# A change to a kernel

A Trainium2 kernel in raw Bass. Each change is traced through the code before it is run; then its result is given, and at the end why.

## The inputs

From the reference program:

~~~python
kernel_name = 'mk_macaron_d1_jaxref_r4_fe6fb5'
~~~

The reference program's inputs, by name, type and shape:

~~~text
L0_attn_u: float32 [2, 1024, 512]
L0_attn_W_in: float32 [2320, 512]
L0_attn_conv_w: float32 [1280, 1, 4]
L0_attn_conv_b: float32 [1280]
L0_attn_dt_bias: float32 [16]
L0_attn_A_log: float32 [16]
L0_attn_D: float32 [16]
L0_attn_norm_w: float32 [1024]
L0_attn_W_out: float32 [512, 1024]
L0_ffn_W_router: float32 [512, 8]
L0_ffn_We_gate: float32 [8, 512, 352]
L0_ffn_We_up: float32 [8, 512, 352]
L0_ffn_We_down: float32 [8, 352, 512]
L0_ffn_Ws_gate: float32 [512, 704]
L0_ffn_Ws_up: float32 [512, 704]
L0_ffn_Ws_down: float32 [704, 512]
~~~

## The kernel

This version passes the check below. Parts that the changes do not touch are left out, as marked.

~~~python
import concourse.bass as bass
from concourse import mybir
P = 128
D = 512
KD = D // P
TOK = 2048
NT = TOK // P
NB = 4
TB = NT // NB
BATCH = 2
BPB = NB // BATCH
TPB = NT // BATCH
NE = 8
FE = 352
NS = 2
# ... lines 16 to 18 left out
SMALL = NE - 1
BIG = (SLOTS - SMALL) // 2
NTL = BIG + SMALL
SJ = NS * NB // 2
JOBS = SJ + SJ
SETS = NS + NTL + NS
RING = 3
# ... lines 26 to 29 left out
TILES = [(2 * BIG + t // 3, 1) if t % 3 == 2 else (2 * (t - t // 3), 2) for t in range(NTL)]
STEPS = [(j, a) for j, (_, count) in enumerate(TILES) for a in range(count)]
# ... lines 32 to 43 left out
NF = len(FCH)
FS = NS * FE
SH_W = [(128, 128, 128), (128, 128, 64)]
SH_AT = [[sum(sum(w) for w in SH_W[:s]) + sum(SH_W[s][:c]) for c in range(NF)] for s in range(NS)]
MIXED = (NS - 1, NF - 1)
SQUARES = KD * FE // P
assert SH_AT[-1][-1] + SH_W[-1][-1] == FS and 2 * SH_W[-1][-1] == P
def square(s, c, part, kc):
    col = 2 * (s * NF + c) + (0 if (s, c) == MIXED else part)
    at = col * KD + kc
    return at // SQUARES % 2, at // (2 * SQUARES), at % SQUARES * P
# ... lines 55 to 58 left out
NCH = 10
# ... lines 60 to 74 left out
HALVES = [(0, 0), (0, 1), (1, 0)]
LOG1P = [1.0 / (2 * k + 1) for k in range(1, 9)]
PLAN = ("ffn", "mixer", "ffn")
class Chain:
    def __init__(self, eng, sem):
        self.eng, self.sem, self.count = eng, sem, 0
    def mark(self, ins):
        ins.then_inc(self.sem, 1)
        self.count += 1
    def join(self):
        self.eng.wait_ge(self.sem, self.count)
# ... lines 86 to 92 stand in the diff
    F, R, B16, U32 = mybir.dt.float32, mybir.dt.float32r, mybir.dt.bfloat16, mybir.dt.uint32
    F16 = mybir.dt.float16
    ACT, ALU, AX = mybir.ActivationFunctionType, mybir.AluOpType, mybir.AxisListType
    def sb(name, shape, dt=F):
        return nc.alloc_sbuf_tensor(name, shape, dt)
# ... lines 98 to 134 left out
    cw = sb("cw", [P, NCH, TAPS + 1])
# ... lines 136 to 143 left out
    def placer(start):
        at = [(start + 63) // 64 * 64]
        def place(name, shape, dt=F):
            size = {F: 4, R: 4, U32: 4, B16: 2, F16: 2}[dt]
            for n in shape[1:]:
                size *= n
            t = nc.alloc_sbuf_tensor_at(name, shape, dt, offset=at[0])
            at[0] += (size + 63) // 64 * 64
# ... lines 152 to 154 left out
    g_lo, u_lo, d_lo = [None] * RING, [None] * RING, [None] * RING
    g_lo[0] = ff("g_lo0", [P, KD, FE], R)
    u_lo[0] = ff("u_lo0", [P, KD, FE], R)
    d_lo[0] = ff("d_lo0", [P, NF, D], R)
    for m in range(1, RING):
        g_lo[m] = ff(f"g_lo{m}", [P, KD, FE], R)
        u_lo[m] = ff(f"u_lo{m}", [P, KD, FE], R)
# ... lines 162 to 164 left out
    g_hi = ff("g_hi", [P, 2, KD, FE], R)
    u_hi = ff("u_hi", [P, 2, KD, FE], R)
    d_lo[2] = ff("d_lo2", [P, NF, D], R)
    d_hi[0] = ff("d_hi0", [P, NF, D], R)
    raw_at = [[nc.alloc_sbuf_tensor_at(f"{what}_raw{m}", t[m][:].shape, F, offset=t[m][:].tensor.manual_sbuf_range[0])
               for m in range(RING)] for what, t in (("g", g_lo), ("u", u_lo), ("d", d_lo))]
    def half_of(piece, h, s):
# ... lines 172 to 181 stand in the diff
    xs0 = ff("xs0", [P, 2, KD, D], R)
    xs1 = ff("xs1", [P, 2, KD, D], R)
    xs = [xs0, xs1]
    xn_at, xs0_at, xs1_at = (t[:].tensor.manual_sbuf_range[0] for t in (xn, xs0, xs1))
    r_a = ff("r_a", [P, NT, NE])
# ... lines 187 to 194 left out
    tmpT = [nc.alloc_sbuf_tensor_at(f"tmpT{at}_{a}", [P, KD, P], F, offset=at + a * D * 4) for at, tiles in spare
            for a in range(tiles)]
    x_raw = [nc.alloc_sbuf_tensor_at(f"x_raw{b}", [P, KD, D], F, offset=at + KD * D * 4)
             for b, at in enumerate((xs0_at, xs1_at))]
    r_in = nc.alloc_sbuf_tensor_at("r_in", [P, SLOTS, NE], F, offset=r_idx[:].tensor.manual_sbuf_range[0])
    r_hl_u = nc.alloc_sbuf_tensor_at("r_hl_u", [P, 2, TOPK * NT], U32, offset=r_cmp[:].tensor.manual_sbuf_range[0])
    r_out = nc.alloc_sbuf_tensor_at("r_out", [P, SLOTS, NE], F, offset=r_a[:].tensor.manual_sbuf_range[0])
# ... lines 202 to 207 left out
    xg = nc.alloc_sbuf_tensor_at("xg", [P, XG, D], F, offset=xn_at)
    yg01 = nc.alloc_sbuf_tensor_at("yg01", [P, 2, TOPK, D], F, offset=xn_at + 2 * KD * WD * 4)
    yg23 = nc.alloc_sbuf_tensor_at("yg23", [P, 2, TOPK, D], F, offset=xn_at + 2 * KD * WD * 4 + 6 * D * 4)
    yg = [yg01[:, 0], yg01[:, 1], yg23[:, 0], yg23[:, 1]]
    ys = nc.alloc_sbuf_tensor_at("ys", [P, 2, 2, D], F, offset=xs0_at)
    xgT = nc.alloc_sbuf_tensor_at("xgT", [P, 2, 2, KD, P], R, offset=xs0_at + 8 * D * 2)
    mx = placer(arena)
    NQ = TB * HEADS
    zs = mx("zs", [P, TB, DI])
    wo = mx("wo", [P, 2, KI, D], R)
    xc = mx("xc", [P, NCH, D])
# ... lines 219 to 227 left out
    d_e = mx("d_e", [P, NQ])
    d_z = mx("d_z", [P, NQ])
# ... lines 230 to 235 left out
    S = mx("S", [P, 2, DI])
# ... lines 237 to 263 left out
    bank = [nc.alloc_psum_tensor(f"bank{i}", [P, 512], F) for i in range(8)]
# ... lines 265 to 267 left out
    c_dve = sem("c_dve")
# ... lines 269 to 305 left out
    f_raw = [[sem(f"f_{what}raw{m}") for m in range(RING)] for what in "gud"]
    f_whi = [sem("f_ghi"), sem("f_uhi"), sem("f_dhi")]
    f_wlo = [sem("f_glo"), sem("f_ulo"), sem("f_dlo")]
# ... lines 309 to 312 left out
    f_hlo = sem("f_hlo")
# ... lines 314 to 344 left out
    m_dx = sem("m_dx")
    m_de = sem("m_de")
# ... lines 347 to 352 left out
    m_zp = sem("m_zp")
    m_z = sem("m_z")
# ... lines 355 to 388 left out
    LATE = {n: 2 * TB + a for a, n in enumerate((27, 29, 32, 34))}
# ... lines 390 to 393 left out
    assert [t for at in sorted(ROUTED_AT) for t in range(*ROUTED_AT[at])] == list(range(NT))
# ... lines 395 to 401 left out
    def wait_residual(eng, k):
        nf, nm = phase_counts(k)
# ... lines 404 to 406 left out
        elif k:
            eng.wait_ge(m_res, nm * NT)
    def turn_waits(eng, i):
        def after(s, n, each_turn, unit=1):
            if i * each_turn + n > 0:
                eng.wait_ge(s, (i * each_turn + n) * unit)
        return after
    def width(u):
        return WD if u == DT_UNIT else WU
    block = nc.Block()
    with block:
        @block.sync
        def _(sp):
            def load_x(b):
                sp.dma_start(X[:, b * TB:(b + 1) * TB, :], x[:, b * TB:(b + 1) * TB, :]).then_inc(s_x[b], 16)
            load_x(0)
            for dst, src in ((wr, w_router), (cw, conv), (hp, heads), (nw, norm_w)):
                sp.dma_start(dst[:], src).then_inc(s_const, 16)
            def ffn(k):
                nf, nm = phase_counts(k)
                def load_piece(piece, e, s):
                    ds = bass.ds(e, 1)
                    to, arrived = raw_at[piece][s % RING][:], f_raw[piece][s % RING]
                    if piece == 0:
# ... lines 431 to 446 stand in the diff
                            sp.wait_ge(f_gu, (nf * JOBS + (s + 1) * SJ // NS) * NF)
                        else:
                            sp.wait_ge(f_dn, (nf * 2 * SJ + (s + 1) * SJ // NS) * TB)
                    else:
                        sp.wait_ge((e_g, e_u, t_dn)[piece], nf * SLOTS + LAST[s - NS] + 1)
                def load(piece, s):
                    if s >= RING:
                        used(piece, s - RING)
                    if s < NS:
                        load_piece(piece, NE + s, s)
                    elif s >= NS + NTL:
                        load_piece(piece, NE + s - NS - NTL, s)
                    else:
                        first, count = TILES[s - NS]
                        at = first + count - 1
                        load_piece(piece, sp.value_load(slot_e[0:1, at:at + 1], min_val=0, max_val=NE - 1), s)
                for piece in range(3):
                    if k and piece < 2:
                        sp.wait_ge(m_yg, 2 * (nm * NT - 2 + piece))
                    elif k:
                        wait_residual(sp, k)
# ... lines 468 to 475 left out
                for b in range(NB):
                    sp.wait_ge(n_xn, nf * NT + (2 * TB if nm and b == 0 else (b + 1) * TB))
                    sp.dma_start(token_x[b * TB * P:(b + 1) * TB * P, :].rearrange("(a p) n -> p a n", p=P),
                                 xn[:, b * TB:(b + 1) * TB]).then_inc(d_xn, 16)
                for t in range(2 * TB):
                    sp.wait_ge(n_cp, nf * 2 * TB + t + 1)
                    at = slice(t % TB * P, (t % TB + 1) * P)
                    sp.dma_start(turned_x[t // TB, :, :, at], tmpT[t][:]).then_inc(b_out, 16)
                sp.wait_ge(n_slot, 2 * (nf + 1))
                sp.wait_ge(b_out, (nf + 1) * 2 * TB * 16)
                for j in range(NTL + NS):
                    for piece in range(3):
                        load(piece, NS + j)
                    if j == RING:
                        sp.wait_ge(f_gu, (nf * JOBS + SJ) * NF)
                        sp.dma_start(x_raw[1][:], turned_x[0]).then_inc(b_in[0], 16)
                sp.wait_ge(e_g, (nf + 1) * SLOTS)
                sp.wait_ge(e_u, (nf + 1) * SLOTS)
                sp.dma_start(x_raw[0][:], turned_x[1]).then_inc(b_in[1], 16)
            def mixer(k):
                nf, _ = phase_counts(k)
                sp.wait_ge(t_dn, nf * SLOTS)
                sp.wait_ge(t_tp, nf * SLOTS)
                sp.dma_start(zs[:], w_out.rearrange("a p k n -> p a (k n)")).then_inc(m_wo_raw, 16)
                for j in range(2):
                    sp.dma_start(w_raw[:, j, :, 0:WU], w_in[j, :, :, 0:WU]).then_inc(m_raw[j], 16)
                for w in range(2, NB * NWU):
                    sp.wait_ge(m_wlo, w - 1)
                    wide = width(ORDER[w % NWU])
                    sp.dma_start(w_raw[:, w % 2, :, 0:wide], w_in[ORDER[w % NWU], :, :, 0:wide]).then_inc(m_raw[w % 2], 16)
# ... lines 506 to 509 left out
            def store(first, tiles):
                sp.dma_start(out[:, first:first + tiles, :], X[:, first:first + tiles, :]).then_inc(s_out, 16)
            sp.wait_ge(f_acc, shared - SJ * TB)
            for b in range(2):
                sp.wait_ge(g_add, routed - TOPK * (NT - (b + 1) * TB))
                store(b * TB, TB)
            sp.wait_ge(g_add, routed)
            sp.wait_ge(f_acc, shared - TB)
            store((2 + SECOND[2]) * TB, TB)
            for a in range(TB):
                sp.wait_ge(f_acc, shared - TB + a + 1)
                store((2 + SECOND[3]) * TB + a, 1)
            sp.wait_ge(s_out, (3 + TB) * 16)
        @block.gpsimd
        def _(pool):
# ... lines 525 to 530 left out
            pool.memset(starts[:, 0:1], 0.0).then_inc(f_hlo, LO0)
# ... lines 532 to 544 left out
            def weights_of(g0, s, pieces=range(2)):
                for piece in pieces:
                    pool.wait_ge(f_whi[piece], g0 + s + 1)
                    pool.tensor_tensor(half_of(piece, 1, s), raw_at[piece][s % RING][:],
                                       half_of(piece, 0, s).bitcast(F), ALU.subtract)\
                        .then_inc(f_wlo[piece], 1)
# ... lines 551 to 554 left out
            def ffn(k):
# ... lines 556 to 566 left out
                def gather(n):
                    if n >= XG:
                        pool.wait_ge(t_tp, nf * SLOTS + n - XG + 1)
                    at = TILES[STEPS[n][0]][0] + STEPS[n][1]
# ... lines 571 to 600 left out
            def mixer(k):
                nf, _ = phase_counts(k)
                pool.wait_ge(m_whi, 1)
                pool.tensor_tensor(w_hl[:, 0, 1, :, 0:WU], w_raw[:, 0, :, 0:WU], w_hl[:, 0, 0, :, 0:WU].bitcast(F),
                                   ALU.subtract).then_inc(m_wlo, 1)
                for piece in range(2):
                    pool.wait_ge(m_wo_hi, piece + 1)
                    pool.tensor_tensor(wo[:, 1, 2 * piece:2 * piece + 2], zs[:, piece].rearrange("p (k n) -> p k n", k=2),
                                       wo[:, 0, 2 * piece:2 * piece + 2].bitcast(F), ALU.subtract).then_inc(m_wo_lo0, 1)
# ... lines 610 to 616 left out
                def turn(i):
                    after = turn_waits(pool, i)
                    def unit_lo(w):
                        after(m_whi, w + 1, BPB * NWU)
                        cols = slice(0, width(ORDER[w % NWU]))
                        pool.tensor_tensor(w_hl[:, w % 2, 1, :, cols], w_raw[:, w % 2, :, cols],
                                           w_hl[:, w % 2, 0, :, cols].bitcast(F), ALU.subtract).then_inc(m_wlo, 1)
                    def rms(n):
                        turn_rms(i, n)
                    for j in range(BPB):
# ... lines 627 to 638 left out
                        for q in range(TB):
# ... lines 640 to 651 left out
                            after(m_dec, j + 1, BPB)
# ... lines 653 to 666 left out
                            if q == TB - 1 and (i, j) != (BATCH - 1, BPB - 1):
# ... lines 668 to 672 left out
                            after(m_z, 8 * (j + 1) - (q < 2), 8 * BPB)
# ... lines 674 to 680 left out
                weights_of(nf * SETS, 0)
                turn_rms(BATCH - 1, TPB - 1)
            for k, what in enumerate(PLAN):
                (ffn if what == "ffn" else mixer)(k)
        @block.scalar
        def _(act):
            act.wait_ge(s_const, 4 * 16)
            own = Chain(act, c_act)
            own.step(act.activation(negA[:], hp[:, HEADS:2 * HEADS], ACT.Exp))
            act.activation(wr_hl[:, :, 0:NE], wr[:], ACT.Copy).then_inc(n_whi, 1)
# ... lines 691 to 703 stand in the diff
                    w = zs[:, c // 2, c % 2 * D:(c % 2 + 1) * D]
                    act.activation(w, w, ACT.Copy, scale=nw[:, c:c + 1]).then_inc(m_wo_n, 1)
            def first_hi(q):
                act.wait_ge(l_tp, q + 1)
                split_hi(xb[:, 0, :, q * P:(q + 1) * P], bank[4 + q][:].rearrange("p (c t) -> p c t", c=KD), l_hi)
            def ffn(k):
                nf, nm = phase_counts(k)
                g0, j0 = nf * SETS, nf * JOBS
                mixer_next = PLAN[k + 1:k + 2] == ("mixer",)
                weights = lambda piece, s: weights_of(nf, piece, s)
                def x_copy(t):
                    act.wait_ge(n_tp, nf * NT - nm * TB + t + 1)
                    if t < 2 * TB:
                        split_hi(xs[t // TB][:, 0, :, t % TB * P:(t % TB + 1) * P],
                                 bank[5 + t % 3][:].rearrange("p (c t) -> p c t", c=KD), b_hi)
                    else:
                        act.activation(tmpT[t - 2 * TB][:], bank[5 + t % 3][:].rearrange("p (c t) -> p c t", c=KD), ACT.Copy)\
                            .then_inc(n_cp, 1)
                def chunk(job, c, par, width, before, between=()):
                    s = (job - j0) // 2 % NS
                    fw = SH_W[s][c]
                    v = job * NF + c
                    act.wait_ge(f_gu, v + 1)
                    act.wait_ge(f_hlo, v - 1 + LO0)
                    rows = slice(P - fw, P) if (s, c) == MIXED else slice(0, fw)
                    act.activation(gate[0:fw, par, 0:width], bank[par][rows, 0:width], ACT.Silu).then_inc(f_silu, 1)
# ... lines 730 to 734 left out
                    split_hi(hT[0:fw, 0, c, 0:width], gate[0:fw, par, 0:width], f_hhi)
                def x_hi(t):
                    act.wait_ge(b_in[t // TB - 2], (nf + 1) * 16)
                    at = slice(t % TB * P, (t % TB + 1) * P)
                    split_hi(xs[(t // TB + 1) % 2][:, 0, :, at], x_raw[(t // TB + 1) % 2][:, :, at], b_hi)
                s0 = nf * SLOTS
                def row_hi(n, bk):
                    act.wait_ge(t_tp, s0 + n + 1)
                    split_hi(xgT[:, n % 2, 0], bank[bk][:].rearrange("p (c t) -> p c t", c=KD), t_hi)
                def hidden(n):
                    act.wait_ge(e_g, s0 + n + 1)
                    act.activation(gate[:, n % 2, 0:FE], bank[n % 2][:, 0:FE], ACT.Silu).then_inc(e_s, 1)
# ... lines 747 to 749 left out
                def result(n):
# ... lines 751 to 756 left out
                    act.activation(ys[:, q, a], bank[Y + n % 2][:], ACT.Copy).then_inc(t_y, 1)
# ... lines 758 to 768 left out
                for job in range(SJ):
# ... lines 770 to 778 left out
                    if job == 0:
                        act.wait_ge(n_sh, nf + 1)
                        act.activation(r_b[:], r_a[:], ACT.Exp).then_inc(n_ex, 1)
                row_hi(0, 0)
                act.wait_ge(f_hlo, (j0 + SJ) * NF + LO0)
# ... lines 784 to 816 left out
            def mixer(k):
# ... lines 818 to 824 left out
                def turn(i):
# ... lines 826 to 848 left out
                    def y_hi(n, halves=range(2)):
                        for half in halves:
                            after(m_F, 2 * n + half + 1, 2 * TPB)
                            after(m_out, n, TPB)
                            split_hi(yT[:, 0, 4 * half:4 * half + 4],
                                     bank[6 + half][:].rearrange("p (c t) -> p c t", c=4), m_yhi)
                    def clamp(n, g):
                        q = n % TB
                        if q == 0:
                            after(m_sums, n // TB + 1, BPB)
# ... lines 859 to 864 left out
                    def decay(n, g):
                        after(m_relu, HG * n + g + 1, HG * TPB)
                        act.activation(L[:, g * GH:(g + 1) * GH], L[:, g * GH:(g + 1) * GH], ACT.Exp, scale=-1.0)\
                            .then_inc(m_L, 1)
                    def z_out(j, u, half):
                        after(m_zp, j * 8 + (u - 5) * 2 + half + 1, 8 * BPB)
                        if u == DT_UNIT:
                            for q in (2 * half, 2 * half + 1):
                                ins = act.activation(zs[:, q, 0:WU], bank[DT_BANKS[q]][:, 0:WU], ACT.Silu)
                            ins.then_inc(m_z, 1)
                            return
                        place = 2 if (u, half) == (NWU - 1, 1) else 6 + half
                        act.activation(zs[:, 2 * half:2 * half + 2, (u - 5) * WU:(u - 4) * WU],
                                       bank[place][:].rearrange("p (q n) -> p q n", q=2), ACT.Silu).then_inc(m_z, 1)
# ... lines 879 to 883 left out
                    for j in range(BPB):
                        for p, u in enumerate(ORDER):
# ... lines 886 to 888 left out
                            if u < 5:
                                for c in (2 * u, 2 * u + 1):
                                    n = j * NCH + c
                                    conv_in(n, c)
                                    if (u, c) == (1, 3):
                                        unit_hi(w + 2)
                                    if c == 1:
                                        after(m_C, max(j * TB - 1, 0), TPB - 1)
# ... lines 897 to 908 stand in the diff
                                    act.wait_ge(m_wo_lo1, 2)
                                    after(m_yg, 2 * j * TB, 2 * TPB)
                                for half in range(2 if u < NWU - 1 else 1):
                                    z_out(j, u, half)
                                    if u == 7:
                                        conv_out(j * NCH + NCH - 2 + half, NCH - 2 + half)
# ... lines 915 to 917 left out
                        for q in range(TB):
# ... lines 919 to 925 left out
                            act.activation(GB[:], bank[3][:, 0:2 * P], ACT.Copy).then_inc(m_Bt, 1)
                            if q >= 1:
                                y_hi(n - 1, (0,))
                            def rows_hi():
                                act.wait_ge(l_tp, i * TPB + (n + TB + 1))
                                split_hi(xb[:, 0, :, q * P:(q + 1) * P], bank[3][:].rearrange("p (c t) -> p c t", c=KD), l_hi)
                            if q == 0:
                                act.activation(wd[:], d_p[:], ACT.Exp)
                                act.activation(dec[:], tot, ACT.Exp)
                                act.activation(ecs[:], pcs, ACT.Exp).then_inc(m_dec, 1)
# ... lines 936 to 949 left out
                            if q == TB - 2 and (i, j) != (BATCH - 1, BPB - 1):
# ... lines 951 to 962 left out
        def _(dve):
# ... lines 964 to 976 left out
            def lo_half(hl_lo, value, hl_hi, signal):
                dve.tensor_tensor(hl_lo, value, hl_hi.bitcast(F), ALU.subtract).then_inc(signal, 1)
            def ffn(k):
                nf, nm = phase_counts(k)
                g0, j0 = nf * SETS, nf * JOBS
# ... lines 982 to 992 left out
                def x_lo_first(tiles):
                    for t in tiles:
                        b = t // TB
                        at = slice(t % TB * P, (t % TB + 1) * P)
# ... lines 997 to 999 left out
                def shift_logits():
# ... lines 1001 to 1006 left out
                    dve.tensor_tensor(r_a[:], r_a[:], each(r_1[:], NE), ALU.subtract).then_inc(n_sh, 1)
# ... lines 1008 to 1073 left out
                def place_experts():
# ... lines 1075 to 1079 left out
                    own.step(dve.tensor_tensor(mine, mine, other, ALU.subtract))
# ... lines 1081 to 1098 left out
                def chunk(job, c, par, width, between=lambda: None):
                    s = (job - j0) // 2 % NS
                    fw = SH_W[s][c]
                    v = job * NF + c
                    up = bank[par if (s, c) == MIXED else 2 + par]
                    dve.wait_ge(f_silu, v + 1)
                    dve.tensor_tensor(gate[0:fw, par, 0:width], gate[0:fw, par, 0:width], up[0:fw, 0:width],
# ... lines 1106 to 1117 stand in the diff
                    dve.wait_ge(g_add, n_add[0])
                def add_shared(b):
                    for a in range(TB):
                        t = b * TB + a
                        dve.wait_ge(f_dn, n_acc[0] + 1)
# ... lines 1123 to 1133 left out
                def x_lo(t):
                    b, at = (t // TB + 1) % 2, slice(t % TB * P, (t % TB + 1) * P)
                    dve.wait_ge(b_hi, nf * NT + t + 1 - nm * TB)
                    lo_half(xs[b][:, 1, :, at], x_raw[b][:, :, at], xs[b][:, 0, :, at], b_lo1)
                def first_lo(q):
                    dve.wait_ge(l_hi, q + 1)
                    lo_half(xb[:, 1, :, q * P:(q + 1) * P], bank[4 + q][:].rearrange("p (c t) -> p c t", c=KD),
                            xb[:, 0, :, q * P:(q + 1) * P], l_lo)
                s0 = nf * SLOTS
                def row_lo(n, bk):
                    dve.wait_ge(t_hi, s0 + n + 1)
                    lo_half(xgT[:, n % 2, 1], bank[bk][:].rearrange("p (c t) -> p c t", c=KD), xgT[:, n % 2, 0], t_lo)
                def hidden(n):
                    dve.wait_ge(e_s, s0 + n + 1)
                    dve.wait_ge(e_u, s0 + n + 1)
                    h = gate[:, n % 2, 0:FE]
                    dve.tensor_tensor(h, h, bank[2 + n % 2][:, 0:FE], ALU.mult).then_inc(e_h, 1)
                def hidden_lo(n):
                    dve.wait_ge(e_hi, s0 + n + 1)
                    lo_half(hT[:, 1, :, 0:P], bank[HT][:, 0:NF * P].rearrange("p (c t) -> p c t", c=NF),
                            hT[:, 0, :, 0:P], e_lo)
                if not nm:
                    block_stats(0)
                if k == 0:
                    dve.wait_ge(s_iota, 1)
                    own.step(dve.tensor_scalar(iota[:], bank[0][:, 0:P], 1.0, None, ALU.subtract))
# ... lines 1160 to 1243 left out
            def mixer(k):
                nf, nm = phase_counts(k)
                wait_residual(dve, k)
                def turn(i):
# ... lines 1248 to 1250 left out
                    def y_lo(n, halves=range(2)):
                        for half in halves:
                            after(m_yhi, 2 * n + half + 1, 2 * TPB)
                            lo_half(yT[:, 1, 4 * half:4 * half + 4],
# ... lines 1255 to 1262 left out
                    for j in range(BPB):
                        def conv(c):
                            n = j * NCH + c
                            after(m_pre, n + 1, BPB * NCH)
                            own.mark(dve.tensor_copy(pre[:, c % 2, 0:TAPS - 1],
                                                     halo[:, c] if j else zero[:].broadcast_to([P, TAPS - 1])))
                            if j < BPB - 1:
                                own.mark(dve.tensor_copy(halo[:, c], pre[:, c % 2, D:D + TAPS - 1]))
                            own.join()
                            for tap in range(TAPS - 1):
                                ins = dve.scalar_tensor_tensor(acc[:, c % 2], pre[:, c % 2, tap:tap + D],
                                                               cw[:, c, tap:tap + 1], acc[:, c % 2], ALU.mult, ALU.add)
                                if tap < TAPS - 2:
                                    own.step(ins)
                            ins.then_inc(m_conv, 1)
                        def softplus():
                            after(m_zp, j * 8 + 2, 8 * BPB)
                            for q in range(TB):
                                own.mark(dve.tensor_tensor(d_x[:, q * HEADS:(q + 1) * HEADS], bank[DT_BANKS[q]][:, WU:WD],
                                                           hp[:, 0:HEADS], ALU.add))
                            own.join()
                            own.step(dve.tensor_scalar(d_q[:], d_x[:], -1.0, None, ALU.mult))
                            dve.tensor_tensor(d_z[:], d_x[:], d_q[:], ALU.min).then_inc(m_dx, 1)
                            own.mark(dve.tensor_scalar(d_x[:], d_x[:], 0.0, None, ALU.max))
                        def log1p():
                            three = lambda t: t[:].rearrange("p (q h) -> p q h", h=HEADS)
                            after(m_de, j + 1, BPB)
                            own.step(dve.tensor_scalar(d_q[:], d_e[:], 2.0, None, ALU.add))
                            own.step(dve.reciprocal(d_p[:], d_q[:]))
                            own.step(dve.tensor_tensor(d_z[:], d_e[:], d_p[:], ALU.mult))
                            own.step(dve.tensor_tensor(d_q[:], d_z[:], d_z[:], ALU.mult))
# ... lines 1294 to 1296 left out
                            own.step(dve.scalar_tensor_tensor(d_p[:], d_p[:], 1.0, d_z[:], ALU.add, ALU.mult))
# ... lines 1298 to 1304 left out
                            own.step(dve.tensor_tensor(two(d_q), two(d_a), aparts[:, 0, :, 0], ALU.subtract))
                            own.step(dve.tensor_copy(aparts[:, 1], copies(d_q)))
                            own.step(dve.tensor_tensor(two(d_a), two(d_q), aparts[:, 1, :, 0], ALU.subtract))
                            dve.tensor_copy(aparts[:, 2], copies(d_a)).then_inc(m_ap, 1)
                        def sums_by_row():
                            csT = bank[5][0:PARTS * ROWS, 0:NQ // ROWS * P].rearrange("p (a t) -> p a t", t=P)
                            third = lambda t, p: t[p * ROWS:(p + 1) * ROWS]
                            after(m_csT, j + 1, BPB)
                            after(m_yd, max(j * TB - 1, 0), TPB - 1)
                            own.step(dve.tensor_copy(cs_rows[:], csT))
                            own.step(dve.tensor_tensor(cs_left, csT, cs_rows[:], ALU.subtract))
                            own.mark(dve.tensor_copy(third(cs_rows, 1), third(cs_left, 1)))
                            own.step(dve.tensor_copy(third(cs_rows, 2), third(cs_left, 2)))
                            own.step(dve.tensor_tensor(third(cs_left, 2), third(cs_left, 2), third(cs_rows, 2), ALU.subtract))
                            dve.tensor_copy(third(cs_rows, 2), third(cs_left, 2)).then_inc(m_rows, 1)
                        def next_stats(q):
                            ln_stats([X[:, (i * TPB + j * TB + q + TB) % NT, :]], [q], l_var)
                        for c in range(NCH):
                            conv(c)
                            if (i or j) and c == 0:
# ... lines 1325 to 1333 stand in the diff
                                after(m_cs, j + 1, BPB)
                                own.step(dve.tensor_copy(sums[:], bank[2][:, NQ:3 * NQ]))
                                dve.tensor_tensor(d_p[:], tot, pcs, ALU.subtract).then_inc(m_sums, 1)
                        next_stats(0)
                        next_stats(1)
                        for q in range(TB):
# ... lines 1340 to 1360 left out
                            if q == 0:
                                after(m_xc, (j + 1) * NCH, BPB * NCH)
# ... lines 1363 to 1451 left out
            dve.tensor_tensor(stri_b[:], tri[:], ident[:], ALU.subtract).then_inc(s_bf, 1)
# ... lines 1453 to 1455 left out
        def _(pe):
# ... lines 1457 to 1461 left out
            def ffn(k):
                nf, nm = phase_counts(k)
                g0, j0 = nf * SETS, nf * JOBS
# ... lines 1465 to 1469 left out
                def logits(t):
                    at, both = t * 2 * NE, slice(t % TB * P, (t % TB + 1) * P)
# ... lines 1472 to 1502 left out
                def ranks():
                    pe.wait_ge(n_msk, nf + 1)
                    pe.wait_ge(f_h, j0 * NF + 2 + H0)
# ... lines 1506 to 1514 left out
                def gate_up(job, c, par, s0, x_of, width, beside=None):
                    s = (job - j0) // 2 % NS
                    v = job * NF + c
                    pe.wait_ge(f_h, v - 1 + H0)
                    first = job == j0 and c == 0
                    terms = [(kc, *halves) for kc in range(KD) for halves in HALVES]
                    if first:
                        terms.sort(key=lambda term: term[1])
                    parts = 1 if (s, c) == MIXED else 2
                    for part, dst in enumerate((bank[par], bank[2 + par])[:parts]):
                        if (s, c, part) == (0, 1, 0):
                            pe.wait_ge(f_wlo[1], g0 + s0 + 1)
                        if (s, c, part) == (0, 2, 1):
                            pe.wait_ge(f_wlo[0], g0 + s0 + 2)
                        for n, (kc, hw, hx) in enumerate(terms):
                            if first and part == 0 and n == 2 * KD:
                                pe.wait_ge(f_wlo[0], g0 + s0 + 1)
                            piece, later, at = square(s, c, part, kc)
                            w = half_of(piece, hw, s0 + later).rearrange("p c n -> p (c n)")
                            ins = pe.matmul(dst[:, 0:width], w[:, at:at + P], x_of(hx, kc),
                                            start=(n == 0), stop=(n == 3 * KD - 1))
                        if part == parts - 1:
                            ins.then_inc(f_gu, 1)
# ... lines 1538 to 1551 stand in the diff
                def row(n, bk):
                    pe.wait_ge(t_xg[n % XG], (nf * len(range(n % XG, SLOTS, XG)) + n // XG + 1) * 16)
                    transpose(bk, xg[:, n % XG], t_tp)
                def place(part):
                    for group in GROUPS_USED[part]:
                        if group == 0:
# ... lines 1558 to 1563 left out
                def project(n, dst, piece, signal):
                    j, a = STEPS[n]
                    if a == 0:
                        pe.wait_ge(f_wlo[piece], g0 + NS + j + 1)
                    m = 0
                    for kc in range(KD):
                        for hx, hw in HALVES:
                            ins = pe.matmul(dst[:, 0:FE], xgT[:, n % 2, hx, kc], half_of(piece, hw, NS + j)[:, kc],
# ... lines 1572 to 1574 left out
                def hidden_features(n):
                    pe.wait_ge(e_h, s0 + n + 1)
                    for c, (f0, fw) in enumerate(FCH):
                        ins = pe.transpose(bank[HT][0:fw, c * P:(c + 1) * P], gate[:, n % 2, f0:f0 + fw], ident[:])
                    ins.then_inc(e_t, 1)
                def routed_down(n):
                    j, a = STEPS[n]
                    pe.wait_ge(e_lo, s0 + n + 1)
                    if a == 0:
                        pe.wait_ge(f_wlo[2], g0 + NS + j + 1)
# ... lines 1585 to 1587 left out
                    for c, (f0, fw) in enumerate(FCH):
                        for hh, hw in HALVES:
                            ins = pe.matmul(bank[Y + n % 2][:], hT[0:fw, hh, c, 0:P], half_of(2, hw, NS + j)[0:fw, c],
# ... lines 1591 to 1596 left out
                for job in range(SJ):
# ... lines 1598 to 1605 left out
                    if half:
                        pe.wait_ge(f_wlo[0], g0 + half + 1)
                        pe.wait_ge(f_wlo[1], g0 + half + 1)
                    elif job == 0:
                        pe.wait_ge(f_whi[0], g0 + 1)
# ... lines 1611 to 1615 left out
                    if job == SJ - 1:
                        pe.wait_ge(f_h, (j0 + job) * NF + 2 + H0)
# ... lines 1618 to 1627 left out
                    pe.wait_ge(f_wlo[2], g0 + half + 1)
# ... lines 1629 to 1632 left out
                for n in range(SLOTS):
                    pe.wait_ge(t_lo, s0 + n + 1)
                    if n == 0:
                        pe.wait_ge(f_h, (j0 + SJ) * NF + H0)
# ... lines 1637 to 1646 left out
                for job in range(SJ):
# ... lines 1648 to 1652 left out
                    pe.wait_ge(f_wlo[0], g0 + NS + NTL + job // 2 + 1)
                    if job >= SJ // NS:
                        pe.wait_ge(f_wlo[1], g0 + NS + NTL + job // 2 + 1)
# ... lines 1656 to 1675 left out
                    pe.wait_ge(f_wlo[2], g0 + NS + NTL + job // 2 + 1)
                    for c in range(NF):
                        down(j0 + SJ + job, c, s, range(TB), free, f_dn)
            def mixer(k):
                def turn(i):
# ... lines 1681 to 1704 left out
                    for j in range(BPB):
# ... lines 1706 to 1751 left out
                        for p, u in enumerate(ORDER):
# ... lines 1753 to 1774 left out
                            else:
                                for half in range(2):
# ... lines 1777 to 1806 left out
                                    ins.then_inc(m_zp, 1)
# ... lines 1808 to 1863 left out
            for k, what in enumerate(PLAN):
                (ffn if what == "ffn" else mixer)(k)
def arrange(inputs):
    import numpy as np
    a = {k: np.asarray(v) for k, v in inputs.items()}
    def by_rows(w, rows=P):
        k = w.shape[-2] // rows
        return np.moveaxis(w.reshape(*w.shape[:-2], k, rows, w.shape[-1]), -3, -2)
    def shared_squares():
        gate, up = by_rows(a["L0_ffn_Ws_gate"]), by_rows(a["L0_ffn_Ws_up"])
        cols = []
        for s in range(NS):
            for c in range(NF):
                f = slice(SH_AT[s][c], SH_AT[s][c] + SH_W[s][c])
                cols += [np.concatenate([up[..., f], gate[..., f]], axis=-1)] if (s, c) == MIXED else [gate[..., f], up[..., f]]
        return np.concatenate([w for col in cols for w in np.moveaxis(col, 1, 0)], axis=1).reshape(P, NS, 2, KD, FE)
    squares = shared_squares()
    def experts(routed, piece):
        return np.concatenate([by_rows(routed), np.moveaxis(squares[:, :, piece], 1, 0)])
    x = a["L0_attn_u"].reshape(NT, P, D).transpose(1, 0, 2)
    w_in = a["L0_attn_W_in"].T
    units = np.concatenate([w_in[:, 2 * DI:2 * DI + 2 * P], w_in[:, DI:2 * DI], w_in[:, :DI]], axis=1)
    units = np.pad(units.reshape(D, NWU, WU), ((0, 0), (0, 0), (0, HEADS)))
    units[:, DT_UNIT, WU:] = w_in[:, 2 * DI + 2 * P:]
    units = by_rows(units.transpose(1, 0, 2))
    taps = np.concatenate([a["L0_attn_conv_w"].reshape(-1, TAPS), a["L0_attn_conv_b"][:, None]], axis=1)
# ... lines 1890 to 1902 stand in the diff
        "norm_w": a["L0_attn_norm_w"].reshape(KI, P).T,
        "w_out": w_out.reshape(P, 4, 2, D).transpose(1, 0, 2, 3),
    }
def kernel(**inputs):
    import numpy as np
# ... lines 1908 to 1911 left out
    for name, a in arrange(inputs).items():
        a = np.ascontiguousarray(a)
# ... lines 1914 to 1916 left out
    program(nc, *args, out)
    got = run_bass_kernel_spmd(nc, [arrays], core_ids=[0]).results[0]["out"]
    return got.transpose(1, 0, 2).reshape(BATCH, TOK // BATCH, D)
~~~

## The check

Each version is built for the chip and then run in the instruction-level simulator with its race detector on. The run must end, and the outputs must be finite and agree with the reference within bounds. A version can fail by a data race, a semaphore race, a deadlock, NaN or inf, wrong values, a read of memory that it has not written, or a refusal by the build. The simulator fills memory that was never written with NaN and refuses most reads of bytes that still belong to an earlier tile.

## Change 1, to the kernel above

~~~diff
--- before.py
+++ after.py
@@ -86,7 +86,7 @@
     def step(self, ins):
         self.mark(ins)
         self.join()
-def program(nc, x, w_router, w_gate, w_up, w_down, w_down_shared, w_in, conv, heads, norm_w, w_out, out):
+def program(nc, x, w_router, w_gate, w_up, w_down, w_in, conv, heads, norm_w, w_out, out):
     token_x = nc.dram_tensor("token_x", (TOK, D), mybir.dt.float32, kind="Internal").ap()
     turned_x = nc.dram_tensor("turned_x", (2, P, KD, D), mybir.dt.float32, kind="Internal").ap()
     routed_y = nc.dram_tensor("routed_y", (SLOTS * P, D), mybir.dt.float32, kind="Internal").ap()
@@ -172,10 +172,6 @@
         if h:
             return (g_lo, u_lo, d_lo)[piece][s % RING][:]
         return d_hi[s % 2][:] if piece == 2 else (g_hi, u_hi)[piece][:, s % 2]
-    def shared_set(s):
-        return s if s < NS else s - NS - NTL if s >= NS + NTL else None
-    def last_rows(s):
-        return FE - 2 * P if shared_set(s) is None else SH_W[shared_set(s)][-1]
     gate = ff("gate", [P, 2, D])
     hT = ff("hT", [P, 2, NF, D], R)
     xn = ff("xn", [P, NT, D])
@@ -431,16 +427,8 @@
                         sp.dma_start(to, w_gate[ds].rearrange("o p c n -> p (o c) n")).then_inc(arrived, 16)
                     elif piece == 1:
                         sp.dma_start(to, w_up[ds].rearrange("o p c n -> p (o c) n")).then_inc(arrived, 16)
-                    elif shared_set(s) is not None:
-                        at, rows = SH_AT[shared_set(s)][0], last_rows(s)
-                        sp.dma_start(to[:, 0:2, :], w_down_shared[at:at + 2 * P, :].rearrange("(c p) n -> p c n", p=P))\
-                            .then_inc(arrived, 16)
-                        sp.dma_start(to[0:rows, 2, :], w_down_shared[at + 2 * P:at + 2 * P + rows, :]).then_inc(arrived, 16)
                     else:
-                        sp.dma_start(to[:, 0:2, :], w_down[ds, 0:2 * P, :].rearrange("o (c p) n -> p (o c) n", p=P))\
-                            .then_inc(arrived, 16)
-                        sp.dma_start(to[0:FE - 2 * P, 2, :], w_down[ds, 2 * P:FE, :].rearrange("o p n -> p (o n)"))\
-                            .then_inc(arrived, 16)
+                        sp.dma_start(to, w_down[ds].rearrange("o p c n -> p (o c) n")).then_inc(arrived, 16)
                 def used(piece, s):
                     if s < NS:
                         if piece < 2:
@@ -691,13 +679,8 @@
             def split_hi(dst, src, signal):
                 act.activation(dst, src, ACT.Copy).then_inc(signal, 1)
             def weights_of(nf, piece, s):
-                raw, hi, fw = raw_at[piece][s % RING][:], half_of(piece, 0, s), last_rows(s)
-                act.wait_ge(f_raw[piece][s % RING], (nf * SETS // RING + s // RING + 1) * (16, 16, 32)[piece])
-                if piece < 2:
-                    split_hi(hi, raw, f_whi[piece])
-                else:
-                    act.activation(hi[:, 0:2], raw[:, 0:2], ACT.Copy)
-                    split_hi(hi[0:fw, 2], raw[0:fw, 2], f_whi[piece])
+                act.wait_ge(f_raw[piece][s % RING], (nf * SETS // RING + s // RING + 1) * 16)
+                split_hi(half_of(piece, 0, s), raw_at[piece][s % RING][:], f_whi[piece])
             def norm_w_out(chunks):
                 act.wait_ge(m_wo_raw, 16)
                 for c in chunks:
@@ -897,12 +880,12 @@
                                         after(m_D, j * TB, TPB - 1)
                                     if 1 <= c < NCH - 1:
                                         conv_out(n - 1, c - 1)
+                                    if c == 4:
+                                        after(m_dx, j + 1, BPB)
+                                        act.activation(d_e[:], d_z[:], ACT.Exp).then_inc(m_de, 1)
                                 if u == 0 and (i or j):
                                     y_hi(j * TB - 1)
                                     squares(j * TB - 1)
-                                if u == 3:
-                                    after(m_dx, j + 1, BPB)
-                                    act.activation(d_e[:], d_z[:], ACT.Exp).then_inc(m_de, 1)
                             else:
                                 if u == DT_UNIT:
                                     act.wait_ge(m_wo_lo0, 2)
@@ -1106,12 +1089,11 @@
                                       ALU.mult).then_inc(f_h, 1)
                     between()
                     dve.wait_ge(f_hhi, v + 1)
-                    lo_half(hT[0:fw, 1, c, 0:width], gate[0:fw, par, 0:width], hT[0:fw, 0, c, 0:width], f_hlo)
+                    lo = hT[fw:P, 0, c, 0:width] if (s, c) == MIXED else hT[0:fw, 1, c, 0:width]
+                    lo_half(lo, gate[0:fw, par, 0:width], hT[0:fw, 0, c, 0:width], f_hlo)
                 def down_lo(s):
-                    fw, raw, hi, lo = last_rows(s), raw_at[2][s % RING][:], half_of(2, 0, s), half_of(2, 1, s)
                     dve.wait_ge(f_whi[2], g0 + s + 1)
-                    dve.tensor_tensor(lo[:, 0:2], raw[:, 0:2], hi[:, 0:2].bitcast(F), ALU.subtract)
-                    lo_half(lo[0:fw, 2], raw[0:fw, 2], hi[0:fw, 2], f_wlo[2])
+                    lo_half(half_of(2, 1, s), raw_at[2][s % RING][:], half_of(2, 0, s), f_wlo[2])
                 n_acc, n_add = [nf * 2 * SJ * TB], [nf * TOPK * NT]
                 def residual_written():
                     dve.wait_ge(f_acc, n_acc[0])
@@ -1325,9 +1307,9 @@
                                 y_lo(j * TB - 1)
                             if (i or j) and c == 3:
                                 residual(j * TB - 1)
-                            if c == NCH - 5:
+                            if c == 3:
                                 softplus()
-                            if c == NCH - 3:
+                            if c == 5:
                                 log1p()
                             if c == NCH - 2:
                                 sums_by_row()
@@ -1538,14 +1520,14 @@
                         for half in range(2 * c + part, 2 * c + (part + 1 if part < parts - 1 else 2)) if beside else ():
                             beside(half)
                 def down(job, c, s, tiles, free, signal):
-                    fw = SH_W[(job - j0) // 2 % NS][c]
+                    terms = [(0, 0), (0, 1)] if ((job - j0) // 2 % NS, c) == MIXED else HALVES
                     pe.wait_ge(f_hlo, job * NF + (c + 1) + LO0)
                     for a in tiles:
                         if c == 0:
                             free(a)
-                        for m, (hh, hw) in enumerate(HALVES):
-                            ins = pe.matmul(bank[4 + a][:], hT[0:fw, hh, c, a * P:(a + 1) * P], half_of(2, hw, s)[0:fw, c],
-                                            start=(c == 0 and m == 0), stop=(c == NF - 1 and m == 2))
+                        for m, (hh, hw) in enumerate(terms):
+                            ins = pe.matmul(bank[4 + a][:], hT[:, hh, c, a * P:(a + 1) * P], half_of(2, hw, s)[:, c],
+                                            start=(c == 0 and m == 0), stop=(c == NF - 1 and m == len(terms) - 1))
                         if c == NF - 1:
                             ins.then_inc(signal, 1)
                 n_acc, s0 = nf * 2 * SJ * TB, nf * SLOTS
@@ -1890,13 +1872,14 @@
     taps = np.concatenate([taps[DI:], taps[:DI]]).reshape(NCH, P, TAPS + 1).transpose(1, 0, 2)
     heads = np.concatenate([a["L0_attn_dt_bias"], a["L0_attn_A_log"], a["L0_attn_D"]])
     w_out = by_rows(a["L0_attn_W_out"].T)
+    routed_down = np.pad(a["L0_ffn_We_down"], ((0, 0), (0, NF * P - FE), (0, 0)))
+    shared_down = np.concatenate([a["L0_ffn_Ws_down"], a["L0_ffn_Ws_down"][-SH_W[MIXED[0]][MIXED[1]]:]])
     return {
         "x": x,
         "w_router": by_rows(a["L0_ffn_W_router"]),
         "w_gate": experts(a["L0_ffn_We_gate"], 0),
         "w_up": experts(a["L0_ffn_We_up"], 1),
-        "w_down": a["L0_ffn_We_down"],
-        "w_down_shared": a["L0_ffn_Ws_down"],
+        "w_down": by_rows(np.concatenate([routed_down, shared_down.reshape(NS, NF * P, D)])),
         "w_in": units,
         "conv": taps,
         "heads": np.broadcast_to(heads, (P, heads.size)),
~~~

### Trace

**Step 1. The hunks.**
- H1: `program` loses `w_down_shared`.
- H2: `shared_set` and `last_rows` are removed.
- H3: piece 2 is loaded by one DMA of `w_down[ds]` into `d_raw`, adding 16 to `f_raw[2]` instead of 32.
- H4: ACT `weights_of` uses factor 16 for every piece and one `split_hi` over the whole `d_hi` tile.
- H5: the ACT `Exp` of `d_z` into `d_e` moves from the end of `u == 3` to the end of `c == 4`.
- H6: DVE `chunk` writes the MIXED low part to `hT[fw:P, 0, c]`; `down_lo` becomes one instruction.
- H7: `softplus` moves from c = 5 to c = 3, and `log1p` from c = 7 to c = 5.
- H8: PE `down` contracts all 128 rows, with two terms for MIXED.
- H9: `arrange` pads the routed rows, doubles the last 64 shared rows, and merges both in `w_down`.

**Step 2. H1, H9: does the argument order match?** The dictionary gives x, w_router, w_gate, w_up, w_down, w_in, conv, heads, norm_w, w_out. The signature lists the same ten, then `out`. The lines making `args` are partly left out, but `for name, a in arrange(inputs).items()` is generic. No printed line still names `w_down_shared`, `shared_set` or `last_rows`.

**Step 3. H9: shapes.** FE = 352 and NF*P = 384, so `np.pad` adds 32 zero rows: (8, 384, 512). Shared down has FS = 704 rows. MIXED is (1, 2) and SH_W[1][2] = 64, so 704 + 64 = 768, reshaped to (2, 384, 512). Concatenation gives (10, 384, 512), and `by_rows` gives (10, 128, 3, 512).
Set 8 holds rows 0..383. Set 9 holds 384..703 and then 640..703 again. Its chunk 2 starts at 384 + 256 = 640, so partitions 0..63 and 64..127 both hold rows 640..703. SH_AT[1] = 384, 512, 640 agrees.

**Step 4. H3: indices and waits.** The first trip, `load(2, 0)`, passes e = 8; s = 1 passes e = 9; a routed trip passes a value limited to 0..7; the last two pass 8 and 9 again. `w_down[ds].rearrange("o p c n -> p (o c) n")` is [128, 3, 512], the shape of `d_lo` [P, NF, D]. Dim 0 is the partition and the row is contiguous.
Each load adds 16. In ffn 0, s = 0 waits 16 and s = 3 waits 32 on `f_raw[2][0]`. Factor 16 matches one DMA. Could two loads fill one count together? Within an ffn, the next load into a slot follows `used(piece, s - RING)`, which waits for PE to finish with that set, and PE waited for `f_wlo[2]`, itself behind the ACT wait; in the second ffn the first three loads follow `wait_residual` instead. They are serial.

**Step 5. H4, H6: whole-tile split.** ACT reads [P, 3, 512] of raw, all written by the one DMA. `f_whi[2]` rises once per set as before. `down_lo` waits for that count, then writes `d_lo` over the aliased raw with equal patterns.
Would 2×_2P break in-place use? The Trainium skill's VectorE page limits `tensor_tensor` to 1× and 2×_1P, so the split-half hazard does not arise. Both SBUF inputs start at partition 0. The rows newly touched in chunk 2 belong to the same tiles; their loads follow `wait_residual` for k = 2, as the loads of chunks 0 and 1 did.

**Step 6. H8: are all 128 rows written before PE reads?** Shared sets (0, 0..2), (1, 0) and (1, 1) have fw = 128: ACT writes `hT[:, 0]` and DVE writes `hT[:, 1]`. For (1, 2), ACT writes rows 0..63 of half 0 and DVE writes rows 64..127 of half 0. PE uses only hh = 0 there, so stale half 1 is never read. Weight rows are all loaded. The wait `f_hlo >= job * NF + (c + 1) + LO0` counts the DVE write.
For job 2, c = 2 it is 9 + LO0, after nine chunk lows. Job 6, in the second pass, behaves alike.

**Step 7. Arithmetic of MIXED.** Term (0, 0) gives h_hi·W_hi + h_lo·W_hi; term (0, 1) gives h_hi·W_lo + h_lo·W_lo. The result is the old three products plus a tiny one, nothing counted twice. `start` needs c == 0, unaffected. `stop` is at m = 1 when c = 2 and `len(terms)` = 2, and at m = 2 for set 0. `ins` is then the last matmul, which carries `signal`.

**Step 8. H6: legality and races of the shifted write.** `lo` is partitions 64..127; the inputs are gate rows 0..63 and hT rows 0..63. The start is a quadrant boundary and both inputs start in quadrant 0, so the hang clause in the Trainium skill's VectorE page does not apply. A differing output quadrant merely holds the instruction. ACT already moves rows 64..127 to 0..63 with `bank[par][rows, ...]` into `gate[0:fw]`.
Earlier PE readers of half 0, chunk 2: DVE waits `f_hhi >= v + 1`, and ACT overwrites rows 0..63 of the same chunk before that signal. ACT's own release wait is in lines 730-734, left out. The reading PE matmul covers all 128 rows in one instruction, so a release that guards rows 0..63 guards 64..127.
The next ACT write of that chunk must follow PE's `down`, which followed `f_hlo`. At the routed boundary ACT also has `act.wait_ge(f_hlo, (j0 + SJ) * NF + LO0)`.

**Step 9. H5, H7: a cycle?** DVE: conv(0..3), residual if a tile is pending, softplus (wait `m_zp >= 2`, raise `m_dx`), conv(4), conv(5), log1p (wait `m_de`). ACT: conv_in(4), conv_out(3), wait `m_dx`, exp, conv_in(5).
conv(3) needs `m_pre` 4, given before c = 4. conv_out(3) needs conv(3), already before softplus. log1p sits after conv(5), which needs conv_in(5), issued after the exp; `m_de` is therefore already on its way. These two engines form no cycle.
The third party is PE: `m_zp` 2 must come without ACT going past c = 4. Initial loads use ORDER positions 0 and 1 at WU width, which fits units 0 and 1, so DT_UNIT is at position 2 or later. ORDER is left out. If it precedes unit 2, ACT's z_out for it is already behind. If it follows unit 2, PE would need banks that conv_in(5) may free. The printed lines do not show the latter.

**Step 10. H7: buffers overwritten earlier.** softplus writes `d_x`, `d_q`, `d_z` two convolutions sooner. `d_z`'s previous reader on another engine is the ACT exp, which `m_de` had ordered before the previous log1p. `d_e`'s previous reader is DVE log1p, older in the FIFO than the `m_dx` producer.
`d_p` is read by ACT for `wd`; log1p waits `m_de`, raised later on ACT's strict FIFO. Other readers of the previous block's dt are in left-out lines; `residual(j * TB - 1)` at c == 3 is printed before softplus, so DVE has already waited for the previous block's last output. `d_x`'s max is marked, and conv(4)'s join completes it before log1p. `sums_by_row` at c = 8 still follows `m_ap`.

**Step 11. Weighing.** No printed line yields a fault. The weights and hidden halves agree in layout, counts and terms. The riskiest new access is the DVE write to `hT[64:128, 0, 2]`, closed by `dve.wait_ge(f_hhi, v + 1)` before and PE's `f_hlo` wait after. The remaining doubt is DT_UNIT's place in ORDER, which could turn the earlier `m_dx` wait into a deadlock. The forecast is a pass.

Verdict before the run: it passes the check (chance of passing: 82 in 100).

### Result

The version failed with a data race.

~~~text
PsumBankConflict: PSUM bank conflict (core 0): DVE READ(bank6) and the earlier Activation READ(bank6) both use PSUM bank 6, partitions 0-31, and nothing orders them: the earlier instruction is Activation instruction #367 and engine DVE is only synchronized with Activation instructions through #364.
Prior Instruction I-4482 : ACT Activation wait:S[m_zp]>=1 out=[dt.float32@zs_102_set:[[4096, 128], [1, 256]]] in=[dt.float32@bank6_set:[[512, 128], [1, 256]], 0, 1, 0] func=ActivationFunctionType.Silu 
Current Instruction I-7496 : DVE TensorTensor wait:S[m_zp]>=2 out=[dt.float32@d_x_112_set:[[64, 128], [1, 16]]] in=[dt.float32@bank6_set+256:[[512, 128], [1, 16]], dt.float32@hp_set:[[48, 128], [1, 16]]] op=AluOpType.add  update:S[c_dve]++1
~~~

## Trying a fix

DVE's read is the first `tensor_tensor` of `softplus`: `bank[DT_BANKS[q]][:, WU:WD]` into `d_x`, waiting for `m_zp` 2. The earlier read, Activation #367, is `z_out` for `DT_UNIT`, half 0, columns 0 to 255 of bank 6, waiting for `m_zp` 1. Both waits name only PE, so they leave the two readers unordered. At c = 5, `conv(5)` had waited for `m_pre` 6, raised by ACT after `z_out`. The line `if c == 3:` leaves only `m_pre` 4; DVE knows ACT through #364. `softplus` needs ACT's completion of both halves. Each raises `m_z` once; `DT_UNIT` comes first among the gate units, as its `m_zp` 1 shows, and a block raises 8, so the count is `j * 8 + 2`. That keeps the earlier place. `log1p` reads no PSUM, and `sums_by_row` did not move.

~~~diff
--- before.py
+++ after.py
@@ -1260,4 +1260,5 @@
                         def softplus():
                             after(m_zp, j * 8 + 2, 8 * BPB)
+                            after(m_z, j * 8 + 2, 8 * BPB)
                             for q in range(TB):
                                 own.mark(dve.tensor_tensor(d_x[:, q * HEADS:(q + 1) * HEADS], bank[DT_BANKS[q]][:, WU:WD],
~~~

The second half's last activation raises `m_z` to `j * 8 + 2`, and ACT's queue puts the other three bank reads before it, so all four DVE reads follow. The new risk is a deadlock if ACT waited for `m_dx` before this `z_out`. The failing run recorded #367 before `softplus` had started, so `z_out` comes first. `residual` already precedes `softplus`, so the `m_yg` wait is likely met. A left-out reader of the dt buffers remains a smaller doubt. Chance of passing: 86 in 100.

The patched version passed the check.

The run confirms that waiting for `m_z` orders all four pairs of reads in `softplus` and brings no deadlock; the patched version was not run on a chip. It cures the fault and keeps the earlier place at c = 3. Given up is any overlap of these reads with ACT's `DT_UNIT` reads. The `m_zp` wait left beside it is now implied: `z_out` half 1 waits for that count itself. The code shows no other place to mend.

## Why change 1 failed

The rule comes from the message and the Trainium skill's PSUM page: two engines may not access one bank and quadrant together, read against read and disjoint columns included. A semaphore that orders each reader behind PE orders neither reader against the other. Before the change, the later `m_pre` count supplied that order, with conv_in(5) likely behind `z_out` on ACT's queue.

That page measured `PSUM_COLLISION` and wrong read data, so a chip is harmed when the reads overlap; this kernel was not run on one.

The trace in hindsight. Step 9 asked only whether the move made a cycle. It wrote "If it precedes unit 2, ACT's z_out for it is already behind" and took a place on ACT's queue to settle the matter. DVE's known progress on ACT was never counted.

Step 10 listed `d_x`, `d_q`, `d_z`, `d_e` and `d_p`, but skipped the PSUM source that `softplus()` reads. The printed `softplus` and `z_out` name the same `bank[DT_BANKS[q]]` and wait on the same `m_zp`. Step 9 had itself put `DT_UNIT` at position 2 or later, so a wait for conv_in(3) could not be taken to cover its `z_out`.

Step 11's "No printed line yields a fault" was therefore false, and the riskiest new access was not the write to `hT[64:128, 0, 2]` but the earlier read of `bank[DT_BANKS[q]]`. The deadlock doubt in steps 9 and 11 was misplaced: the patched version keeps the moved `m_dx` wait and finishes. Steps 3, 6 and 7 hold; the patched version keeps the changes that they judge.

To carry over. When an access to a PSUM bank moves past waits on another engine, list every other engine's access to the same quadrants of that bank, reads included, and check which remaining wait orders each pair.
